# A change to a kernel

A Trainium2 kernel in raw Bass. Each change is traced through the code before it is run; then its result is given, and at the end why.

## The inputs

From the reference program:

~~~python
kernel_name = 'mk_gnn_resnorm_d1_gnn_r8_5393a1'
~~~

The reference program's inputs, by name, type and shape:

~~~text
x: float32 [6250, 128]
src: int32 [206250]
dst: int32 [206250]
edge_attr_32: float32 [206250, 32]
edge_attr_32_n2: float32 [206250, 32]
edge_weight: float32 [206250]
L0_gnn_rad_W1: float32 [32, 128]
L0_gnn_rad_b1: float32 [128]
L0_gnn_rad_W2: float32 [128, 128]
L0_gnn_rad_b2: float32 [128]
L0_gnn_sph_W1: float32 [32, 128]
L0_gnn_sph_b1: float32 [128]
L0_gnn_sph_W2: float32 [128, 128]
L0_gnn_sph_b2: float32 [128]
L0_gnn_Wq: float32 [128, 128]
L0_gnn_Wk: float32 [128, 128]
L0_gnn_Wv: float32 [128, 128]
~~~

## The kernel

This version passes the check below. Parts that the changes do not touch are left out, as marked.

~~~python
import concourse.bass as bass
from concourse import mybir
from contextlib import ExitStack
D = 128
H = 8
HD = 16
R = 32
G = 512
TG = G // 128
W = 32
NPART = 3
QW = 128 // NPART
BS, BA, LOADED = 4, 4, 32
RS, RA = 40, 44
USE_S, USE_A = 3, 4
def rows_upto(g, rate):
    return rate * g // 4
def registers(rate, block, others=0):
    most = max(rows_upto(b + block, rate) - rows_upto(b, rate) for b in range(0, 4, block))
    return -(-(others + most) // 4) * 4
QL = 2
LS, LA = registers(RS, BS, QL), registers(RA, BA)
def row_tiles(n_groups, rate, lag, taken):
    at, u, done = [], 0, 0
    while True:
        while rows_upto(done, rate) < 128 * (u + 1):
            done += 1
        fit = [g for g in (*range(done + lag, n_groups - 1), *range(done + lag - 1, done, -1))
               if g < n_groups - 1 and g not in taken]
        if not fit:
            return at
        at.append(fit[0])
        u += 1
def row_plan(n_groups):
    at_s = row_tiles(n_groups, RS, USE_S, ())
    at_a = row_tiles(n_groups, RA, USE_A, at_s)
    return at_s, at_a
NORM_LAG, NORM_GAP = 3, 8
GUESS, NEWTON = float(0x5F3759DF), 11
def norm_plan(n_nodes, n_edges, n_groups):
    at, g = [], 0
    for c in range(n_nodes // 128):
        g = max(-(-(c + 1) * 128 * n_edges // (n_nodes * G)) + NORM_LAG, g + NORM_GAP)
        if g > n_groups - 12 and g != n_groups - 4:
            break
        at.append(g)
    return at
def groups(n_edges):
    ng = -(-n_edges // G)
    return ng + (-ng) % 4
def gnn_program(nc, n_edges, xT, xN, srcT, dstT, dstB, dst0, dstQ, cutT, rowS, rowA, ef, w1, b1, w2r, w2s, b2r, b2s, wq, wk, wv, cst, lim, out):
# ... lines 52 to 55 left out
    ALU = mybir.AluOpType
    ACT = mybir.ActivationFunctionType
    AX = mybir.AxisListType
    N = xT.shape[1]
    NG = dst0.shape[0]
    T = NG * TG
    NC = -(-N // 128)
    NW = -(-N // W)
    NQ = -(-(NW * W + QW + 1) // 128) * 128
    NF = N // 128
    TAIL = N - NF * 128
    CUT = TAIL // 16 * 16
    NE = -(-n_edges // G)
    SE = TG * min(16, NG // 2)
    NP = -(-NE // 2)
    NQP = -(-NE // 4)
    assert NQ < 32768 and N >= 128
    KS, ES, DS, QS, HS, MS, OS, WS = 15, 3, 2, 4, 4, 4, 3, 6
    HX = min(7, NE - 1, SE // TG, -(-NC // 4) - 2)
# ... lines 75 to 78 left out
    KT = TG - 1
    at_n = norm_plan(N, n_edges, NE)
    use_n = {g: c for c, g in enumerate(at_n)}
    NN = len(at_n)
    LC = max(0, NE - 6)
    late = [c for c, g in enumerate(at_n) if g > NE - 12]
    left = list(range(NN, NC))
    NL = len(left)
    batches = [left[i:i + 4] for i in range(0, NL, 4)]
    assert len(batches) <= 8 and len(late) <= 1
    def gathered(g):
        return KT if g in use_s or g in use_a else TG
    kvtab = nc.dram_tensor("kvtab", [NC * 128, 2 * D], f32, kind="Internal").ap()
    qtab = nc.dram_tensor("qtab", [NQ, NPART * D], bf16, kind="Internal").ap()
    dst16 = nc.dram_tensor("dst16", [NG, G], i16, kind="Internal").ap()
    u8 = mybir.dt.uint8
    KVROW, QROW, QBYTES = 4 * 2 * D, 2 * NPART * D, 128 * 2 * D
# ... lines 96 to 99 left out
    with ctx:
        def sb(name, shape, dt):
            return ctx.enter_context(nc.sbuf_tensor(name, shape, dt))
        def sem(name):
            return nc.alloc_semaphore(name)
        sp, pool, act, dve, pe = nc.sync, nc.gpsimd, nc.scalar, nc.vector, nc.tensor
        hidden = ctx.enter_context(nc.psum_tensor("hidden", [128, 4, 512], f32))
        HB = [hidden[:, i, :] for i in range(4)]
        bank = HB + [ctx.enter_context(nc.psum_tensor(f"bank{i}", [128, 512], f32)) for i in range(4, 8)]
        WB = bank[4:6]
        QB = bank[6]
        SB = bank[7]
        accT = sb("accT", [128, NQ], f32)
        srcS = sb("srcS", [128, T], i32)
        cutS = sb("cutS", [128, T], f32)
        rel = sb("rel", [128, T], f32)
        basep = sb("basep", [128, NG], f32)
        basei = sb("basei", [1, NG], i32)
        baseq = sb("baseq", [1, 2], i32)
        npass = sb("npass", [1, 1], i32)
        cS = sb("cS", [128, 1 + W + 3 + 256 + W], f32)
        pidx = cS[:, 0:1]
        iota = cS[:, 1:1 + W]
        pmask = cS[0:3, 1 + W:4 + W]
        centre = cS[:, 4 + W:4 + W + 128]
        fold = cS[:, 4 + W + 256:4 + W + 256 + W]
        eye = cS[:, 4 + W + 128:4 + W + 256]
        W1 = sb("W1", [128, D], f32)
        W2r = sb("W2r", [D, D], f32)
        W2s = sb("W2s", [D, D], f32)
        B1 = sb("B1", [D, 2], f32)
        b2p = sb("b2p", [3, 512], bf16)
        b2f = sb("b2f", [128, D], f32)
        coef = sb("coef", [128, 2, 2 * TG * H], f32)
        ones3 = sb("ones3", [3, 128], bf16)
# ... lines 135 to 140 left out
        step = sb("step", [128, 1], f32)
        sq = sb("sq", [128, max(1, NL), D], f32)
        kvh = sb("kvh", [128, HX * TG, 2 * D], f32)
        assert BS == 4 and (NE - 1) % 4 >= 2
        rowsS = sb("rowsS", [NG // 4, LS], i32)
        rowsA = sb("rowsA", [NG // 4, 4 // BA * LA], i32)
# ... lines 147 to 154 left out
        warm = sb("warm", [128, 1], f32)
        first = sem("m_first")
        m_kv = [sem(f"m_kv{i}") for i in range(KS)]
        m_ef = [sem(f"m_ef{i}") for i in range(ES)]
        m_db = [sem(f"m_db{i}") for i in range(DS)]
        m_qw = [sem(f"m_qw{i}") for i in range(QS)]
        m_l1, m_si, m_w, m_q, m_ot, m_oh = [
            sem(f"m_{n}") for n in ("l1", "si", "w", "q", "ot", "oh")]
        m_t1, m_t2, m_rd, m_al, m_msg, m_sc, m_acc, m_up = [
            sem(f"m_{n}") for n in ("t1", "t2", "rd", "al", "msg", "sc", "acc", "up")]
        m_part, m_fold, m_bias = sem("m_part"), sem("m_fold"), sem("m_bias")
        m_cut = sem("m_cut")
        m_half, m_qc = sem("m_half"), sem("m_qc")
        m_sq, m_nw, m_y = sem("m_sq"), sem("m_nw"), sem("m_y")
        m_sd, m_rr = sem("m_sd"), sem("m_rr")
        f_t, f_sq, f_sd, f_rs, f_y = [sem(f"f_{n}") for n in ("t", "sq", "sd", "rs", "y")]
        m_out = [sem(f"m_out{i}") for i in range(2)]
        m_kvS = [sem(f"m_kvS{i}") for i in range(2)]
        m_kvA = [sem(f"m_kvA{i}") for i in range(2)]
        last = sem("m_last")
        sems = range(first.num, last.num + 1)
        f_out = sem("f_out")
        with ExitStack() as pre:
            def psb(name, shape, dt):
                return pre.enter_context(nc.sbuf_tensor(name, shape, dt))
            assert T <= ES * 2 * G and T <= DS * 4 * G
            dsti = eft[:, :, :, :].rearrange("p k a g -> p (k a g)")[:, 0:T].bitcast(i32)
            db16 = dbt[:, :, :, :].rearrange("p b a g -> p (b a g)")[:, 0:T]
            dbi = cutS[:, :].bitcast(i32)
            d0i = psb("d0i", [128, NG], i32)
            WA = psb("WA", [D, 3 * D], f32)
            KN, QN = 2 * KS, 5
            qx = psb("qx", [128, QN, 4, NPART, D], bf16)
            def kvs(b, n):
                return kvt[:, b % KN // 2, 2 * (b % 2):2 * (b % 2) + n, :]
            def qs(b):
                return qx[:, b % QN, :, :, :]
# ... lines 192 to 215 left out
            NK = -(-NC // 2)
            NQB = -(-NC // 4)
            XC = 1024
            cuts = [0, 256] + list(range(XC, N, XC))
            s_xt = [sem(f"s_xt{i}") for i in range(len(cuts))]
            def flat(t):
                return t.rearrange("n g -> (n g)").rearrange("(p c) -> p c", p=128)
            sp.dma_start(WA[:, 0:D], wk).then_inc(s_wkv, 16)
            sp.dma_start(WA[:, D:2 * D], wv).then_inc(s_wkv, 16)
            for i, c in enumerate(cuts):
                e = cuts[i + 1] if i + 1 < len(cuts) else N
                sp.dma_start(accT[:, c:e], xT[:, c:e]).then_inc(s_xt[i], 16)
            sp.dma_start(WA[:, 2 * D:3 * D], wq).then_inc(s_wq, 16)
            act.dma_start(srcS[:, 0:SE], srcT[:, 0:SE]).then_inc(s_src, 16)
# ... lines 230 to 236 left out
            act.dma_start(dsti[:, :], dstT).then_inc(s_dst, 16)
            pool.memset(accT[:, N:NQ], 0.0).then_inc(s_set, 1)
            pool.memset(ones[:, :], 1.0).then_inc(s_set, 1)
            pool.memset(ones3[:, :], 1.0).then_inc(s_set, 1)
# ... lines 241 to 249 left out
            def pair(c):
                lo = c // 2 * 2
                return lo * 128, min(2, NC - lo)
            def nodes(c):
                lo, k = pair(c)
                return accT[:, lo:lo + k * 128].rearrange("p (m a) -> p a m", a=k)[:, c % 2, :]
            def xload(c):
                lo, k = pair(c)
                return max(i for i, a in enumerate(cuts) if a <= min(lo + k * 128 - 1, N - 1))
# ... lines 259 to 261 left out
            for c in range(NC):
# ... lines 263 to 272 left out
                if c == NC * 11 // 16:
                    pe.wait_ge(s_bad, 1)
                    pe.matmul(SB[:, 0:1], ones[:, :], mm[:, 4:5], start=True, stop=True).then_inc(s_badp, 1)
            act.wait_ge(s_eps, 1)
            act.activation(warm[:, :], eps[:, :], ACT.Silu)
            for b in range(NK):
# ... lines 279 to 282 left out
                act.activation(kvs(b, n), HB[b % 3][:, 0:n * 256].rearrange("p (a f) -> p a f", a=n),
                               ACT.Copy).then_inc(s_kvc, 1)
            dch = [0]
            def link(ins):
                dch[0] += 1
                ins.then_inc(s_d, 1)
                dve.wait_ge(s_d, dch[0])
            def grouped(t):
                return t.rearrange("p (g t) -> p g t", t=TG)
            def spread(t):
                return t[:, :].rearrange("p (g a) -> p g a", a=1).broadcast_to([128, NG, TG])
            def pairs(t):
                return t[:, 0:NG].rearrange("p (u k) -> p u k", k=2)
            def first_of_pair(t):
                return pairs(t)[:, :, 0:1].broadcast_to([128, NG // 2, 2])
# ... lines 298 to 315 left out
            link(dve.tensor_scalar(mm[0:1, 8:9], mm[0:1, 7:8], 0.0, None, ALU.is_lt))
            dve.tensor_tensor(mm[0:1, 4:5], mm[0:1, 4:5], mm[0:1, 8:9], ALU.add).then_inc(s_bad, 1)
            dve.tensor_tensor(b2f[:, :], b2w[:, 0:D], b2w[:, D:2 * D], ALU.add).then_inc(s_w1, 1)
            bs, br_, bt = b2w[0:3, 2 * D:3 * D], b2w[0:3, 3 * D:4 * D], b2t[:, :]
            link(dve.tensor_tensor(bs, b2w[0:3, 0:D], b2w[0:3, D:2 * D], ALU.add))
# ... lines 321 to 337 left out
            dve.tensor_tensor(grouped(rel[:, :]), grouped(dsti[:, :]), spread(base), ALU.subtract).then_inc(s_win, 1)
            dve.tensor_scalar(pairs(basep), first_of_pair(base), pidx, None, ALU.add).then_inc(s_win, 1)
            dve.tensor_copy(basei[:, :], base[0:1, :]).then_inc(s_win, 1)
            dve.tensor_scalar(baseq[:, :], base[0:1, 0:2], float(QROW), None, ALU.mult).then_inc(s_win, 1)
            nkv, nqo = [0] * KN, [0] * QN
# ... lines 343 to 352 left out
            def features(q, signal):
                sp.dma_start(eft[:, q % ES, :, :], ef[2 * q:2 * q + 2, :, :].rearrange("a p g -> p a g")
                             ).then_inc(signal, 16)
            def destinations(b, signal):
                sp.dma_start(dbt[:, b % DS, :, :].rearrange("p a g -> p (a g)"),
                             dst16[4 * b:4 * b + 4, :].rearrange("(o a) g -> o (a g)", o=1)
                             .broadcast_to([128, 4 * G])).then_inc(signal, 16)
            def features_landed(q):
                return 16 * sum(i % ES == q % ES for i in range(1, q + 1))
            def destinations_landed(b):
                return 16 * sum(i % DS == b % DS for i in range(1, b + 1))
            XB = [HB[3], QB]
            PB = [(HB[0], HB[1]), (HB[2], SB)]
            def turn(h):
                pe.wait_ge(s_xg[h], 16 * TG)
                if h >= 2:
                    pe.wait_ge(s_xc, h - 1)
                for t in range(TG):
                    m = pe.matmul(XB[h % 2][:, t * 128:(t + 1) * 128], kvh[:, h * TG + t, 0:D], eye,
                                  start=True, stop=True)
                m.then_inc(s_xp, 1)
            def project(h):
                pe.wait_ge(s_xc, h + 1)
                if h >= 2:
                    pe.wait_ge(s_ha, h - 1)
                    pe.wait_ge(s_hd, h - 1)
                for t in range(TG):
                    m = pe.matmul(PB[h % 2][t // 2][:, (t % 2) * 256:(t % 2 + 1) * 256],
                                  xgT[:, h % 2, t * 128:(t + 1) * 128], WA[:, 0:2 * D], start=True, stop=True)
                    if t % 2 == 1:
                        m.then_inc(s_hp, 1)
# ... lines 384 to 398 left out
            def qpart(b, i):
                return qs(b)[:, 0:min(4, NC - 4 * b), i, :]
            def qleft(t, b):
                return t[:, b % 2, 0:min(4, NC - 4 * b), :]
            def qfull(b):
                n = min(4, NC - 4 * b)
                return WB[b % 2][:, 0:n * D].rearrange("p (a f) -> p a f", a=n)
            for b in range(NQB + 1):
                if b - 1 in at_x:
                    h = at_x.index(b - 1)
                    act.wait_ge(s_xp, h + 1)
                    if h >= 2:
                        act.wait_ge(s_hp, 2 * (h - 1))
                    act.activation(xgT[:, h % 2, :], XB[h % 2][:, :], ACT.Copy).then_inc(s_xc, 1)
                if b < NQB:
                    act.wait_ge(s_qp, b + 1)
                    if b >= QN:
                        act.wait_ge(s_qo[b % QN], 16 * (b // QN))
                    act.activation(qpart(b, 0), qfull(b), ACT.Copy).then_inc(s_q1, 1)
                if b >= 1:
                    act.wait_ge(s_r0, b)
                    act.activation(qpart(b - 1, 1), qleft(t1, b - 1), ACT.Copy).then_inc(s_q2, 1)
                if b == NQB // 2:
                    for i in range(KN):
                        act.wait_ge(s_kvo[i], nkv[i])
                if b - 3 in at_x:
                    h = at_x.index(b - 3)
                    act.wait_ge(s_hp, 2 * h + 1)
                    act.activation(kvh[:, h * TG:h * TG + 2, :], PB[h % 2][0][:, :].rearrange("p (a f) -> p a f", a=2),
                                   ACT.Copy).then_inc(s_ha, 1)
            for b in range(NQB + 1):
                if b < NQB:
# ... lines 431 to 488 left out
            for eng in (act, dve):
                eng.wait_ge(s_zo, 16 * len(range(NC * 128, NQ, 128)))
                for i in range(QN):
                    eng.wait_ge(s_qo[i], nqo[i])
# ... lines 493 to 501 left out
            pe.wait_ge(s_ha, HX)
            pe.wait_ge(s_hd, HX)
            pe.wait_ge(s_xc, HX)
            sp.wait_ge(s_win, 4)
            pe.wait_ge(s_w1, 5)
            act.wait_ge(s_w1, 5)
            pe.wait_ge(s_par, n_par)
            dve.wait_ge(s_set, 3)
        oh = sb("oh", [128, WS, TG, W], f32)
        part = sb("part", [128, 2, D], f32)
        partn = sb("partn", [128, 2, 2 * D], f32)
        hs = sb("hs", [128, HS, 2, G], f32)
        t2 = sb("t2", [128, TG, D], f32)
        msg = sb("msg", [128, MS, TG, D], f32)
        dve_base = [dve.alloc_register(f"dve_base{i}") for i in range(4)]
        sp_block = [sp.alloc_register(f"sp_block{i}") for i in range(LS)]
        sp_base, sp_row = sp_block[0:QL], sp_block[QL:LS]
        act_row = [act.alloc_register(f"act_row{i}") for i in range(LA)]
        with nc.Fori(0, passes):
            def start_of(reg, last):
                return bass.RuntimeValue.of_register_unchecked(reg, min_val=0, max_val=last)
            def kv_row(reg):
                return kv_bytes[bass.ds(start_of(reg, (N - 1) * KVROW), KVROW)].rearrange("(o f) -> o f", o=1)
            def sp_load(g):
                for a in range(0, LS, LOADED):
                    e = min(LS, a + LOADED)
                    sp.load(sp_block[a:e], rowsS[g // 4:g // 4 + 1, a:e])
            def sp_rows(g):
                for r in range(rows_upto(g, RS), rows_upto(g + 1, RS)):
                    u, p = r // 128, r % 128
                    if u < len(at_s):
                        if p == 0 and u >= 2:
                            sp.wait_ge(m_msg, at_s[u - 2] + 1)
                        sp.dma_start(kvS[p:p + 1, u % 2, :].bitcast(u8), kv_row(sp_row[r - rows_upto(g // BS * BS, RS)])
                                     ).then_inc(m_kvS[u % 2], 16)
            def query_rows(u, reg):
                if u >= QS:
                    sp.wait_ge(m_q, 2 * (u - QS) + 2)
                at = start_of(reg, NQ * QROW - QBYTES)
                sp.dma_start(qwt[:, u % QS, :].bitcast(u8),
                             q_bytes[bass.ds(at, QBYTES)].rearrange("(n f) -> n f", n=128)
                             ).then_inc(m_qw[u % QS], 16)
            def store(c):
                sp.wait_ge(m_y, c + 1)
                sp.dma_start(out[c * 128:(c + 1) * 128, :], partn[:, c % 2, D:2 * D]).then_inc(m_out[c % 2], 16)
            def rows(b):
                return sq[:, 4 * b:4 * b + len(batches[b]), :]
            def columns(b):
                return slice(batches[b][0], batches[b][-1] + 1)
            for i in range(QN):
                sp.wait_ge(s_qo[i], nqo[i])
            sp.wait_ge(s_zo, 16 * len(range(NC * 128, NQ, 128)))
            sp.load(sp_base, baseq[0:1, 0:QL])
            query_rows(0, sp_base[0])
            features(1, m_ef[1])
            for g in range(NE):
                if g % BS == 0:
                    sp_load(g)
                if g % 2 == 0 and g + 2 < NE:
                    query_rows(g // 2 + 1, sp_base[g // 2 % 2])
                b, q = g // 4 + 1, g // 4 + 2
                if b < NQP and (g == 0 or g % 4 == 2 and b >= 2):
                    if b >= DS:
                        sp.wait_ge(m_ot, 4 * (b - DS + 1))
                    destinations(b, m_db[b % DS])
                if g % 4 == 3 and q < NQP:
                    if q >= ES:
                        sp.wait_ge(m_l1, 8 * (q - ES + 1))
# ... lines 570 to 594 left out
            for i in range(2):
                sp.wait_ge(m_out[i], 16 * len(range(i, NN, 2)))
            for g in range(HX, NE):
                if g == SE // TG:
# ... lines 599 to 606 left out
            def l1(p):
                q = p // 2
                if q == 0:
                    pe.wait_ge(s_ef0, 16)
                else:
                    pe.wait_ge(m_ef[q % ES], features_landed(q))
                for i in range(2 * min(2, NE - 2 * p)):
                    if p >= 1:
                        pe.wait_ge(m_si, 2 * (p - 1) + i % 2 + 1)
                    pe.matmul(HB[i][:, :], W1[32 * i:32 * i + 32, :], eft[32 * i:32 * i + 32, q % ES, p % 2, :],
                              start=True, stop=True).then_inc(m_l1, 1)
            def gq(g):
                if g == 0:
                    pe.wait_ge(s_q3, NQB)
                    pe.wait_ge(s_tab, 48)
                if g >= 1:
                    pe.wait_ge(m_t2, g)
                pe.wait_ge(m_qw[g // 2 % QS], 16 * (g // 2 // QS + 1))
                pe.wait_ge(m_ot, g + 1)
                for t in range(TG):
                    m = pe.matmul(QB[:, t * D:(t + 1) * D], ot[:, g % OS, t * 128:(t + 1) * 128],
                                  qwt[:, g // 2 % QS, :], start=True, stop=True)
                m.then_inc(m_q, 1)
            def l2(g):
                pe.wait_ge(m_si, 2 * (g // 2) + 2)
                if g >= 2:
                    pe.wait_ge(m_bias, g - 1)
                for j, w2 in ((0, W2r), (1, W2s)):
                    for t in range(TG):
                        m = pe.matmul(WB[g % 2][:, t * D:(t + 1) * D], hs[:, g % HS, j, t * 128:(t + 1) * 128],
                                      w2[:, :], start=(g < 2 and j == 0 and t == 0), stop=(g >= 2 and j == 1),
                                      skip_group_check=True)
                if g < 2:
                    m = pe.matmul(WB[g % 2][:, :], ones3[:, :], b2p[:, :], start=False, stop=True,
                                  skip_group_check=True)
                m.then_inc(m_w, 1)
            def strips(g):
                return HB[NE - 1 - g] if g >= NE - 3 else SB
            def scat(g):
                pe.wait_ge(m_msg, g + 1)
                if g >= NE - 3:
                    pe.wait_ge(m_si, 2 * NP)
                elif g >= 1:
                    pe.wait_ge(m_acc, g)
                for t in range(TG):
                    m = pe.matmul(strips(g)[32 * t:32 * t + W, 0:D], oh[:, g % WS, t, :], msg[:, g % MS, t, :],
                                  start=True, stop=True)
                if g in use_n:
                    c = use_n[g]
                    m = pe.matmul(strips(g)[:, D:2 * D], accT[:, c * 128:(c + 1) * 128], centre,
                                  start=True, stop=True)
                m.then_inc(m_sc, 1)
            def scat_whole(g):
                pe.wait_ge(m_oh, g + 2)
                pe.wait_ge(m_half, 1)
                for t in range(TG):
                    if t == TG // 2:
                        pe.wait_ge(m_msg, g + 1)
                    m = pe.matmul(strips(g)[:, 2 * D:2 * D + W], msg[:, g % MS, t, :], oh[:, g % WS, t, :],
                                  start=(t == 0), stop=(t == TG - 1))
                m.then_inc(m_sc, 1)
            def parts(g):
                if g in use_n:
                    return partn[:, use_n[g] % 2, 0:D]
                return part[:, g % 2, :]
            def fold_tiles(g):
                pe.wait_ge(m_part, g + 1)
                pe.matmul(strips(g)[:, 2 * D:2 * D + W], parts(g), fold,
                          start=True, stop=True).then_inc(m_fold, 1)
            l1(0)
            for g in range(NE):
                if 3 <= g < NE - 2:
                    scat(g - 3)
                l2(g)
                if g == NE - 2:
                    scat(g - 3)
                    gq(g)
                if g == NE - 1:
                    gq(g)
                    scat(g - 3)
                if g >= 3:
                    fold_tiles(g - 3)
                if g < NE - 2:
                    gq(g)
                if g % 2 == 0 and g // 2 + 1 < NP:
                    l1(g // 2 + 1)
            scat(NE - 3)
            scat(NE - 2)
            fold_tiles(NE - 3)
            fold_tiles(NE - 2)
            scat_whole(NE - 1)
            pe.wait_ge(m_acc, NE)
            for b, cs in enumerate(batches):
                for j, c in enumerate(cs):
                    m = pe.matmul(bank[b][:, j * D:(j + 1) * D], accT[:, c * 128:(c + 1) * 128], centre,
                                  start=True, stop=True)
                m.then_inc(f_t, 1)
            def tiles(t):
                return t.rearrange("p (t f) -> p t f", t=TG)
            qlast = t1[:, NE % 2, :, :]
            def silu(p):
                n = min(2, NE - 2 * p)
                if p == 0:
                    act.wait_ge(s_tab, 48)
                if 2 * p + n > HS:
                    act.wait_ge(m_w, 2 * p + n - HS)
                act.wait_ge(m_l1, 4 * p + 2 * n)
                for j in range(2):
                    act.activation(hs[:, 2 * p % HS:2 * p % HS + n, j, :],
                                   hidden[:, 0:2 * n, :].rearrange("p (a j) f -> p a j f", j=2)[:, :, j, :],
                                   ACT.Silu, bias=B1[:, j:j + 1]).then_inc(m_si, 1)
            def bias(g):
                act.wait_ge(m_t1, g - 1)
                act.activation(tiles(WB[g % 2][:, :]),
                               b2f[:, :].rearrange("p (a f) -> p a f", a=1).broadcast_to([128, TG, D]),
                               ACT.Copy).then_inc(m_bias, 1)
            def act_rows_upto(g):
                return rows_upto(g, RA)
            def act_rows(g):
                for at, a, e in ((0, 0, min(LA, LOADED)), (2, LOADED, LA)):
                    if g % BA == at and a < e:
                        act.load(act_row[a:e], rowsA[g // BA:g // BA + 1, a:e])
                for r in range(act_rows_upto(g), act_rows_upto(g + 1)):
                    u, p = r // 128, r % 128
                    if u < len(at_a):
                        if p == 0 and u >= 2:
                            act.wait_ge(m_msg, at_a[u - 2] + 1)
                        act.dma_start(kvA[p:p + 1, u % 2, :].bitcast(u8), kv_row(act_row[r - rows_upto(g // BA * BA, RA)])
                                      ).then_inc(m_kvA[u % 2], 16)
            def square(c):
                g = at_n[c]
                act.wait_ge(m_part, g + 1)
                if c >= 1:
                    act.wait_ge(m_sq, c)
                act.activation(sq[:, 0, :], partn[:, c % 2, D:2 * D], ACT.Square, scale=D ** -0.5,
                               accum_out=ss[:, c:c + 1]).then_inc(m_sq, 1)
            def scale(c):
                act.wait_ge(m_nw, NEWTON * (c + 1))
                scale_by(c)
            def scale_by(c):
                act.activation(partn[:, c % 2, D:2 * D], partn[:, c % 2, D:2 * D], ACT.Copy,
                               scale=rs[:, c:c + 1]).then_inc(m_y, 1)
            def late_collect(g):
                act.wait_ge(m_sc, g + 1)
                if g >= 2:
                    act.wait_ge(m_fold, g - 1)
                if g in use_n:
                    c = use_n[g]
                    if c >= 2:
                        act.wait_ge(m_out[c % 2], 16 * (c // 2))
                    act.activation(partn[:, c % 2, :], strips(g)[:, 0:2 * D], ACT.Copy).then_inc(m_part, 1)
                else:
                    act.activation(part[:, g % 2, :], strips(g)[:, 0:D], ACT.Copy).then_inc(m_part, 1)
            for g in range(NE + 12):
                if g < NE and g % 2 == 0:
                    silu(g // 2)
                if 2 <= g < NE:
                    bias(g)
                if g - 5 in use_n and use_n[g - 5] not in late:
                    square(use_n[g - 5])
                if g - 12 in use_n and use_n[g - 12] not in late:
                    scale(use_n[g - 12])
                if g < NE:
                    act_rows(g)
                if g == min(3, NE - 1):
                    act.dma_start(cutS[:, SE:T], cutT[:, SE:T]).then_inc(m_cut, 16)
                if LC <= g - 4 < NE - 1:
                    late_collect(g - 4)
                if g == NE - 1:
                    act.activation(rooted[:, :], eps[:, :], ACT.Sqrt)
                    act.wait_ge(m_q, NE)
                    act.wait_ge(m_t2, NE - 1)
                    act.activation(qlast[:, :, :], tiles(QB[:, :]), ACT.Copy).then_inc(m_qc, 1)
                if g - 5 in use_n and use_n[g - 5] in late:
                    c = use_n[g - 5]
                    square(c)
                    act.wait_ge(m_sq, c + 1)
                    act.activation(var[:, c:c + 1], ss[:, c:c + 1], ACT.Sqrt, bias=eps[:, :]).then_inc(m_sd, 1)
                if g - 12 in use_n and use_n[g - 12] in late:
                    act.wait_ge(m_rr, 1)
                    scale_by(use_n[g - 12])
            for b, cs in enumerate(batches):
                act.wait_ge(f_t, b + 1)
                for j, c in enumerate(cs):
                    m = act.activation(rows(b)[:, j, :], bank[b][:, j * D:(j + 1) * D], ACT.Square,
                                       accum_out=ss[:, c:c + 1])
                m.then_inc(f_sq, 1)
                act.wait_ge(f_sq, b + 1)
                act.activation(var[:, columns(b)], ss[:, columns(b)], ACT.Sqrt, bias=eps[:, :],
                               scale=1.0 / D).then_inc(f_sd, 1)
            for b, cs in enumerate(batches):
                if cs[-1] == NF and CUT:
# ... lines 799 to 802 left out
            def window_T(g):
                b = g // 4
                if b == 0:
                    dve.wait_ge(s_db0, 16)
                else:
                    dve.wait_ge(m_db[b % DS], destinations_landed(b))
                if g >= OS:
                    dve.wait_ge(m_q, g - OS + 1)
                dve.tensor_scalar(ot[:, g % OS, :], dbt[:, b % DS, g % 4, :], basep[:, g:g + 1], None,
                                  ALU.is_equal).then_inc(m_ot, 1)
            def window(g):
                if g >= WS:
                    dve.wait_ge(m_sc, g - WS + 1)
                dve.tensor_tensor(oh[:, g % WS, :, :],
                                  iota.rearrange("p (a w) -> p a w", a=1).broadcast_to([128, TG, W]),
                                  rel[:, g * TG:(g + 1) * TG].rearrange("p (t a) -> p t a", a=1)
                                  .broadcast_to([128, TG, W]), ALU.is_equal).then_inc(m_oh, 1)
            def weigh_window(g):
                dve.wait_ge(m_oh, g + 1)
                dve.tensor_tensor(oh[:, g % WS, :, :], oh[:, g % WS, :, :],
                                  cutS[:, g * TG:(g + 1) * TG].rearrange("p (t a) -> p t a", a=1)
                                  .broadcast_to([128, TG, W]), ALU.mult).then_inc(m_oh, 1)
            def windows_upto(g):
                return min(NE, g + 1 + min(2, max(0, g - (NE - 8) + 1)))
            def collect(g):
                dve.wait_ge(m_sc, g + 1)
                if g >= 2:
                    dve.wait_ge(m_fold, g - 1)
                if g in use_n:
                    c = use_n[g]
                    if c >= 2:
                        dve.wait_ge(m_out[c % 2], 16 * (c // 2))
                    dve.tensor_copy(partn[:, c % 2, :], strips(g)[:, 0:2 * D]).then_inc(m_part, 1)
                else:
                    dve.tensor_copy(part[:, g % 2, :], strips(g)[:, 0:D]).then_inc(m_part, 1)
            def first_guess(c):
                v, r = var[:, c:c + 1], rs[:, c:c + 1]
                dve.wait_ge(m_sq, c + 1)
                dve.tensor_scalar(v, ss[:, c:c + 1], 1e-5, None, ALU.add).then_inc(m_nw, 1)
                dve.wait_ge(m_nw, NEWTON * c + 1)
                dve.tensor_scalar(r.bitcast(i32), v.bitcast(i32), -0.5, GUESS, ALU.mult, ALU.add).then_inc(m_nw, 1)
            def refine(c, i):
                v, r = var[:, c:c + 1], rs[:, c:c + 1]
                n = NEWTON * c + 2 + 3 * i
                dve.wait_ge(m_nw, n)
                dve.tensor_scalar(step[:, :], r, r, v, ALU.mult, ALU.mult).then_inc(m_nw, 1)
                dve.wait_ge(m_nw, n + 1)
                dve.tensor_scalar(step[:, :], step[:, :], -0.5, 1.5, ALU.mult, ALU.add).then_inc(m_nw, 1)
                dve.wait_ge(m_nw, n + 2)
                dve.tensor_scalar(r, r, step[:, :], None, ALU.mult).then_inc(m_nw, 1)
            def accumulate(g):
                if g % 4 == 0:
                    dve.load(dve_base, basei[0:1, g:g + 4])
                at = dve.snap(dve_base[g % 4], min_val=0, max_val=NQ - W)
                dve.wait_ge(m_fold, g + 1)
                if g >= 1:
                    dve.wait_ge(m_acc, g)
                dve.tensor_tensor(accT[:, bass.ds(at, W)], accT[:, bass.ds(at, W)], strips(g)[:, 2 * D:2 * D + W],
                                  ALU.add).then_inc(m_acc, 1)
            def accumulate_whole(g):
                if g % 4 == 0:
                    dve.load(dve_base, basei[0:1, g:g + 4])
                at = dve.snap(dve_base[g % 4], min_val=0, max_val=NQ - W)
                dve.wait_ge(m_acc, g)
                dve.wait_ge(m_sc, g + 1)
                dve.scalar_tensor_tensor(accT[:, bass.ds(at, W)], strips(g)[:, 2 * D:2 * D + W], 1.0 / 64,
                                         accT[:, bass.ds(at, W)], ALU.mult, ALU.add).then_inc(m_acc, 1)
            def kv_rows(g):
                if g < HX:
                    return kvh[:, g * TG:(g + 1) * TG, :]
                return kvt[:, (g - HX) % KS, :, :]
            def kv_parts(g):
                rows = kv_rows(g)
                if g in use_s:
                    return (0, KT, rows[:, 0:KT, :]), (KT, TG, kvS[:, use_s[g] % 2:use_s[g] % 2 + 1, :])
                if g in use_a:
                    return (0, KT, rows[:, 0:KT, :]), (KT, TG, kvA[:, use_a[g] % 2:use_a[g] % 2 + 1, :])
                return ((0, TG, rows),)
            def alpha(g):
                return coef[:, g % 2, 0:TG * H]
            def cut_alpha(g):
                return coef[:, g % 2, TG * H:2 * TG * H]
# ... lines 885 to 887 left out
            for g in range(NE - 1):
# ... lines 889 to 901 left out
                if 3 <= g < NE - 2:
                    accumulate(g - 3)
                if g + 2 < NE:
                    window_T(g + 2)
                if g - 5 in use_n:
                    first_guess(use_n[g - 5])
                for i in range(3):
                    if g - 6 - i in use_n:
                        refine(use_n[g - 6 - i], i)
                dve.wait_ge(m_t1, g + 1)
                dve.wait_ge(m_q, g + 1)
                dve.tensor_tensor(t2[:, :, :], tiles(QB[:, :]), t1[:, s, :, :], ALU.mult).then_inc(m_t2, 1)
                dve.wait_ge(m_t2, g + 1)
                dve.tensor_reduce(alpha(g),
                                  t2[:, :, :].rearrange("p t (h d) -> p (t h) d", h=H),
                                  AX.X, ALU.add).then_inc(m_rd, 1)
                for k in range(windows_upto(g - 1) if g else 0, windows_upto(g)):
                    window(k)
                if 0 <= g - 2 < LC:
                    collect(g - 2)
                if g >= NE - 2:
                    accumulate(g - 3)
                if g == SE // TG:
                    dve.wait_ge(m_cut, 16)
                dve.wait_ge(m_rd, g + 1)
                dve.tensor_tensor(cut_alpha(g).rearrange("p (t h) -> p t h", h=H),
                                  alpha(g).rearrange("p (t h) -> p t h", h=H),
                                  cutS[:, g * TG:(g + 1) * TG].rearrange("p (t a) -> p t a", a=1)
                                  .broadcast_to([128, TG, H]), ALU.mult).then_inc(m_al, 1)
                dve.wait_ge(m_al, g + 1)
                for a, b, kv in kv_parts(g):
                    m = dve.tensor_tensor(msg[:, g % MS, a:b, :].rearrange("p t (h d) -> p t h d", h=H),
                                          kv[:, :, D:2 * D].rearrange("p t (h d) -> p t h d", h=H),
                                          cut_alpha(g)[:, a * H:b * H].rearrange("p (t h a) -> p t h a", h=H, a=1)
                                          .broadcast_to([128, b - a, H, HD]), ALU.mult)
                m.then_inc(m_msg, 1)
            def head_sums(g, a, b):
                return dve.tensor_reduce(alpha(g)[:, a * H:b * H],
                                         t2[:, a:b, :].rearrange("p t (h d) -> p (t h) d", h=H), AX.X, ALU.add)
            def weighted(g, a, b):
                return dve.tensor_tensor(msg[:, g % MS, a:b, :].rearrange("p t (h d) -> p t h d", h=H),
                                         kv_rows(g)[:, a:b, D:2 * D].rearrange("p t (h d) -> p t h d", h=H),
                                         alpha(g)[:, a * H:b * H].rearrange("p (t h a) -> p t h a", h=H, a=1)
                                         .broadcast_to([128, b - a, H, HD]), ALU.mult)
# ... lines 946 to 949 left out
            dve.tensor_tensor(wq, wq, qlast, ALU.mult).then_inc(m_t1, 1)
            accumulate(NE - 4)
            dve.wait_ge(m_t1, g + 1)
            dve.wait_ge(m_kv[(g - HX) % KS], 16 * sum(gathered(i) for i in range(HX + (g - HX) % KS, g + 1, KS)))
# ... lines 954 to 957 left out
            weighted(g, 0, TG // 2).then_inc(m_half, 1)
            head_sums(g, TG // 2, TG).then_inc(m_rd, 1)
            dve.wait_ge(m_rd, g + 2)
            weighted(g, TG // 2, TG).then_inc(m_msg, 1)
            accumulate(NE - 3)
            accumulate(NE - 2)
            for c in late:
                dve.wait_ge(m_sd, 1)
                dve.reciprocal(rs[:, c:c + 1], var[:, c:c + 1]).then_inc(m_rr, 1)
            accumulate_whole(NE - 1)
            dve.wait_ge(m_acc, NE)
            for b, cs in enumerate(batches):
                n = len(cs)
                dve.wait_ge(f_sd, b + 1)
                dve.reciprocal(rs[:, columns(b)], var[:, columns(b)]).then_inc(f_rs, 1)
                dve.wait_ge(f_rs, b + 1)
                dve.tensor_tensor(rows(b), bank[b][:, 0:n * D].rearrange("p (a f) -> p a f", a=n),
                                  rs[:, columns(b)].rearrange("p (c a) -> p c a", a=1).broadcast_to([128, n, D]),
                                  ALU.mult).then_inc(f_y, 1)
            last_start = 4 * ((NE - 1) // 4)
            pool.wait_ge(m_ot, NE)
            pool.tensor_scalar(basep[:, :], basep[:, :], float(W), None, ALU.add).then_inc(m_up, 1)
            pool.wait_ge(m_oh, NE)
            pool.tensor_scalar(rel[:, :], rel[:, :], -float(W), None, ALU.add).then_inc(m_up, 1)
            pool.wait_ge(m_up, 1)
            pool.wait_ge(m_q, NE)
            pool.wait_ge(m_acc, last_start + 1)
            pool.tensor_scalar(basei[:, :], basei[:, :], float(W), None, ALU.add).then_inc(m_up, 1)
            pool.tensor_scalar(baseq[:, :], basep[0:1, 0:2], float(QROW), None, ALU.mult).then_inc(m_up, 1)
            pool.tensor_scalar(rowsS[:, 0:QL], rowsS[:, 0:QL], float(W * QROW), None, ALU.add).then_inc(m_up, 1)
            pool.wait_ge(m_up, 5)
            for i in range(KS):
# ... lines 990 to 994 left out
def kernel(x, src, dst, edge_attr_32, edge_attr_32_n2, edge_weight, L0_gnn_rad_W1, L0_gnn_rad_b1, L0_gnn_rad_W2,
           L0_gnn_rad_b2, L0_gnn_sph_W1, L0_gnn_sph_b1, L0_gnn_sph_W2, L0_gnn_sph_b2, L0_gnn_Wq, L0_gnn_Wk, L0_gnn_Wv):
    import numpy as np
    import concourse.bacc as bacc
    from concourse.bass_utils import run_bass_kernel_spmd
    n_nodes, n_edges = x.shape[0], src.shape[0]
    ng = groups(n_edges)
    pad = ng * G - n_edges
    def arr(a):
        return np.ascontiguousarray(a)
    def edge_cols(a, mode):
        a = np.pad(arr(a), (0, pad), mode=mode)
        return arr(a.reshape(ng * TG, 128).T)
    def feat(a):
        a = np.pad(arr(a), ((0, pad), (0, 0)))
        return a.reshape(ng, G, R).transpose(0, 2, 1)
    cst = np.zeros((128, 1 + W + 3 + 256 + W), np.float32)
    cst[:, 0] = np.arange(128) // NPART
    cst[:, 1:1 + W] = np.arange(W)
    cst[0:3, 1 + W:4 + W] = np.eye(3)
    cst[:, 4 + W:4 + W + 128] = np.eye(128) - 1.0 / D
    cst[:, 4 + W + 128:4 + W + 256] = np.eye(128)
    cst[:, 4 + W + 256:] = np.tile(np.eye(W), (128 // W, 1)) / 64.0
    w1 = np.concatenate([arr(L0_gnn_rad_W1), arr(L0_gnn_sph_W1)] * 2, 0)
    dst_pad = np.pad(arr(dst), (0, pad), mode="edge")
    src_tiles = np.pad(arr(src), (0, pad)).reshape(ng, TG, 128)
    def row_table(at, rate, block, others=0):
        flat = np.zeros(rows_upto(ng, rate), src_tiles.dtype)
        flat[:128 * len(at)] = src_tiles[at, TG - 1].reshape(-1)
        table = np.zeros((ng // block, registers(rate, block, others)), src_tiles.dtype)
        for b in range(ng // block):
            rows = flat[rows_upto(b * block, rate):rows_upto((b + 1) * block, rate)]
            table[b, others:others + len(rows)] = rows
        return table.reshape(ng // 4, -1)
    def norm_limits(n_nodes, n_edges, ng):
        limit = np.zeros((1, ng), np.float32)
        for c, g in enumerate(norm_plan(n_nodes, n_edges, -(-n_edges // G))):
            limit[0, g:] = 128 * (c + 1)
        return limit
# ... lines 1034 to 1051 left out
    args = {n: nc.dram_tensor(f"in_{n}", a.shape, mybir.dt.from_np(a.dtype), kind="ExternalInput").ap()
            for n, a in data.items()}
    out = nc.dram_tensor("out_0", (n_nodes, D), mybir.dt.float32, kind="ExternalOutput").ap()
# ... lines 1055 to 1058 left out
~~~

## The check

Each version is built for the chip and then run in the instruction-level simulator with its race detector on. The run must end, and the outputs must be finite and agree with the reference within bounds. A version can fail by a data race, a semaphore race, a deadlock, NaN or inf, wrong values, a read of memory that it has not written, or a refusal by the build. The simulator fills memory that was never written with NaN and refuses most reads of bytes that still belong to an earlier tile. The race detector takes semaphore waits and drains, with what follows from them, as order. Queue order serves between TensorE's matmuls and transposes, except in the row-tile case below; on another engine it does not order a compute instruction's write after an earlier compute instruction's read, whatever the distance. It also counts as data races, when nothing orders them, two engines on one PSUM bank and 32-partition quadrant, reads included; two matmuls from different row tiles of one tiling mode into one bank and quadrant; and two Pool instructions in which different Q7 cores both read or both write the same 16 partitions, the cores being counted from each operand's start partition. A wait on an engine's compute instruction covers its earlier compute instructions. Most reads of SBUF or PSUM bytes last written under another tensor's name are refused, padding included.

## Change 1, to the kernel above

~~~diff
--- before.py
+++ after.py
@@ -117,12 +117,11 @@
         basei = sb("basei", [1, NG], i32)
         baseq = sb("baseq", [1, 2], i32)
         npass = sb("npass", [1, 1], i32)
-        cS = sb("cS", [128, 1 + W + 3 + 256 + W], f32)
+        cS = sb("cS", [128, 1 + W + 3 + 256], f32)
         pidx = cS[:, 0:1]
         iota = cS[:, 1:1 + W]
         pmask = cS[0:3, 1 + W:4 + W]
         centre = cS[:, 4 + W:4 + W + 128]
-        fold = cS[:, 4 + W + 256:4 + W + 256 + W]
         eye = cS[:, 4 + W + 128:4 + W + 256]
         W1 = sb("W1", [128, D], f32)
         W2r = sb("W2r", [D, D], f32)
@@ -162,7 +161,7 @@
             sem(f"m_{n}") for n in ("l1", "si", "w", "q", "ot", "oh")]
         m_t1, m_t2, m_rd, m_al, m_msg, m_sc, m_acc, m_up = [
             sem(f"m_{n}") for n in ("t1", "t2", "rd", "al", "msg", "sc", "acc", "up")]
-        m_part, m_fold, m_bias = sem("m_part"), sem("m_fold"), sem("m_bias")
+        m_part, m_bias = sem("m_part"), sem("m_bias")
         m_cut = sem("m_cut")
         m_half, m_qc = sem("m_half"), sem("m_qc")
         m_sq, m_nw, m_y = sem("m_sq"), sem("m_nw"), sem("m_y")
@@ -508,8 +507,7 @@
             pe.wait_ge(s_par, n_par)
             dve.wait_ge(s_set, 3)
         oh = sb("oh", [128, WS, TG, W], f32)
-        part = sb("part", [128, 2, D], f32)
-        partn = sb("partn", [128, 2, 2 * D], f32)
+        partn = sb("partn", [128, 2, D], f32)
         hs = sb("hs", [128, HS, 2, G], f32)
         t2 = sb("t2", [128, TG, D], f32)
         msg = sb("msg", [128, MS, TG, D], f32)
@@ -543,7 +541,7 @@
                              ).then_inc(m_qw[u % QS], 16)
             def store(c):
                 sp.wait_ge(m_y, c + 1)
-                sp.dma_start(out[c * 128:(c + 1) * 128, :], partn[:, c % 2, D:2 * D]).then_inc(m_out[c % 2], 16)
+                sp.dma_start(out[c * 128:(c + 1) * 128, :], partn[:, c % 2, :]).then_inc(m_out[c % 2], 16)
             def rows(b):
                 return sq[:, 4 * b:4 * b + len(batches[b]), :]
             def columns(b):
@@ -642,6 +640,8 @@
                 m.then_inc(m_w, 1)
             def strips(g):
                 return HB[NE - 1 - g] if g >= NE - 3 else SB
+            def sums(g):
+                return strips(g)[:, 2 * D:2 * D + W]
             def scat(g):
                 pe.wait_ge(m_msg, g + 1)
                 if g >= NE - 3:
@@ -649,8 +649,8 @@
                 elif g >= 1:
                     pe.wait_ge(m_acc, g)
                 for t in range(TG):
-                    m = pe.matmul(strips(g)[32 * t:32 * t + W, 0:D], oh[:, g % WS, t, :], msg[:, g % MS, t, :],
-                                  start=True, stop=True)
+                    m = pe.matmul(sums(g), msg[:, g % MS, t, :], oh[:, g % WS, t, :],
+                                  start=(t == 0), stop=(t == TG - 1))
                 if g in use_n:
                     c = use_n[g]
                     m = pe.matmul(strips(g)[:, D:2 * D], accT[:, c * 128:(c + 1) * 128], centre,
@@ -662,17 +662,9 @@
                 for t in range(TG):
                     if t == TG // 2:
                         pe.wait_ge(m_msg, g + 1)
-                    m = pe.matmul(strips(g)[:, 2 * D:2 * D + W], msg[:, g % MS, t, :], oh[:, g % WS, t, :],
+                    m = pe.matmul(sums(g), msg[:, g % MS, t, :], oh[:, g % WS, t, :],
                                   start=(t == 0), stop=(t == TG - 1))
                 m.then_inc(m_sc, 1)
-            def parts(g):
-                if g in use_n:
-                    return partn[:, use_n[g] % 2, 0:D]
-                return part[:, g % 2, :]
-            def fold_tiles(g):
-                pe.wait_ge(m_part, g + 1)
-                pe.matmul(strips(g)[:, 2 * D:2 * D + W], parts(g), fold,
-                          start=True, stop=True).then_inc(m_fold, 1)
             l1(0)
             for g in range(NE):
                 if 3 <= g < NE - 2:
@@ -684,16 +676,12 @@
                 if g == NE - 1:
                     gq(g)
                     scat(g - 3)
-                if g >= 3:
-                    fold_tiles(g - 3)
                 if g < NE - 2:
                     gq(g)
                 if g % 2 == 0 and g // 2 + 1 < NP:
                     l1(g // 2 + 1)
             scat(NE - 3)
             scat(NE - 2)
-            fold_tiles(NE - 3)
-            fold_tiles(NE - 2)
             scat_whole(NE - 1)
             pe.wait_ge(m_acc, NE)
             for b, cs in enumerate(batches):
@@ -734,29 +722,23 @@
                         act.dma_start(kvA[p:p + 1, u % 2, :].bitcast(u8), kv_row(act_row[r - rows_upto(g // BA * BA, RA)])
                                       ).then_inc(m_kvA[u % 2], 16)
             def square(c):
-                g = at_n[c]
-                act.wait_ge(m_part, g + 1)
+                act.wait_ge(m_part, c + 1)
                 if c >= 1:
                     act.wait_ge(m_sq, c)
-                act.activation(sq[:, 0, :], partn[:, c % 2, D:2 * D], ACT.Square, scale=D ** -0.5,
+                act.activation(sq[:, 0, :], partn[:, c % 2, :], ACT.Square, scale=D ** -0.5,
                                accum_out=ss[:, c:c + 1]).then_inc(m_sq, 1)
             def scale(c):
                 act.wait_ge(m_nw, NEWTON * (c + 1))
                 scale_by(c)
             def scale_by(c):
-                act.activation(partn[:, c % 2, D:2 * D], partn[:, c % 2, D:2 * D], ACT.Copy,
+                act.activation(partn[:, c % 2, :], partn[:, c % 2, :], ACT.Copy,
                                scale=rs[:, c:c + 1]).then_inc(m_y, 1)
             def late_collect(g):
+                c = use_n[g]
                 act.wait_ge(m_sc, g + 1)
-                if g >= 2:
-                    act.wait_ge(m_fold, g - 1)
-                if g in use_n:
-                    c = use_n[g]
-                    if c >= 2:
-                        act.wait_ge(m_out[c % 2], 16 * (c // 2))
-                    act.activation(partn[:, c % 2, :], strips(g)[:, 0:2 * D], ACT.Copy).then_inc(m_part, 1)
-                else:
-                    act.activation(part[:, g % 2, :], strips(g)[:, 0:D], ACT.Copy).then_inc(m_part, 1)
+                if c >= 2:
+                    act.wait_ge(m_out[c % 2], 16 * (c // 2))
+                act.activation(partn[:, c % 2, :], strips(g)[:, D:2 * D], ACT.Copy).then_inc(m_part, 1)
             for g in range(NE + 12):
                 if g < NE and g % 2 == 0:
                     silu(g // 2)
@@ -770,7 +752,7 @@
                     act_rows(g)
                 if g == min(3, NE - 1):
                     act.dma_start(cutS[:, SE:T], cutT[:, SE:T]).then_inc(m_cut, 16)
-                if LC <= g - 4 < NE - 1:
+                if g - 4 in use_n and g - 4 >= LC:
                     late_collect(g - 4)
                 if g == NE - 1:
                     act.activation(rooted[:, :], eps[:, :], ACT.Sqrt)
@@ -825,16 +807,11 @@
             def windows_upto(g):
                 return min(NE, g + 1 + min(2, max(0, g - (NE - 8) + 1)))
             def collect(g):
+                c = use_n[g]
                 dve.wait_ge(m_sc, g + 1)
-                if g >= 2:
-                    dve.wait_ge(m_fold, g - 1)
-                if g in use_n:
-                    c = use_n[g]
-                    if c >= 2:
-                        dve.wait_ge(m_out[c % 2], 16 * (c // 2))
-                    dve.tensor_copy(partn[:, c % 2, :], strips(g)[:, 0:2 * D]).then_inc(m_part, 1)
-                else:
-                    dve.tensor_copy(part[:, g % 2, :], strips(g)[:, 0:D]).then_inc(m_part, 1)
+                if c >= 2:
+                    dve.wait_ge(m_out[c % 2], 16 * (c // 2))
+                dve.tensor_copy(partn[:, c % 2, :], strips(g)[:, D:2 * D]).then_inc(m_part, 1)
             def first_guess(c):
                 v, r = var[:, c:c + 1], rs[:, c:c + 1]
                 dve.wait_ge(m_sq, c + 1)
@@ -854,17 +831,11 @@
                 if g % 4 == 0:
                     dve.load(dve_base, basei[0:1, g:g + 4])
                 at = dve.snap(dve_base[g % 4], min_val=0, max_val=NQ - W)
-                dve.wait_ge(m_fold, g + 1)
                 if g >= 1:
                     dve.wait_ge(m_acc, g)
-                dve.tensor_tensor(accT[:, bass.ds(at, W)], accT[:, bass.ds(at, W)], strips(g)[:, 2 * D:2 * D + W],
-                                  ALU.add).then_inc(m_acc, 1)
-            def accumulate_whole(g):
-                if g % 4 == 0:
-                    dve.load(dve_base, basei[0:1, g:g + 4])
-                at = dve.snap(dve_base[g % 4], min_val=0, max_val=NQ - W)
-                dve.wait_ge(m_acc, g)
                 dve.wait_ge(m_sc, g + 1)
+                if g in use_n and g >= LC:
+                    dve.wait_ge(m_part, use_n[g] + 1)
                 dve.scalar_tensor_tensor(accT[:, bass.ds(at, W)], strips(g)[:, 2 * D:2 * D + W], 1.0 / 64,
                                          accT[:, bass.ds(at, W)], ALU.mult, ALU.add).then_inc(m_acc, 1)
             def kv_rows(g):
@@ -917,7 +888,7 @@
                                   AX.X, ALU.add).then_inc(m_rd, 1)
                 for k in range(windows_upto(g - 1) if g else 0, windows_upto(g)):
                     window(k)
-                if 0 <= g - 2 < LC:
+                if g - 2 in use_n and g - 2 < LC:
                     collect(g - 2)
                 if g >= NE - 2:
                     accumulate(g - 3)
@@ -964,7 +935,7 @@
             for c in late:
                 dve.wait_ge(m_sd, 1)
                 dve.reciprocal(rs[:, c:c + 1], var[:, c:c + 1]).then_inc(m_rr, 1)
-            accumulate_whole(NE - 1)
+            accumulate(NE - 1)
             dve.wait_ge(m_acc, NE)
             for b, cs in enumerate(batches):
                 n = len(cs)
@@ -1008,13 +979,12 @@
     def feat(a):
         a = np.pad(arr(a), ((0, pad), (0, 0)))
         return a.reshape(ng, G, R).transpose(0, 2, 1)
-    cst = np.zeros((128, 1 + W + 3 + 256 + W), np.float32)
+    cst = np.zeros((128, 1 + W + 3 + 256), np.float32)
     cst[:, 0] = np.arange(128) // NPART
     cst[:, 1:1 + W] = np.arange(W)
     cst[0:3, 1 + W:4 + W] = np.eye(3)
     cst[:, 4 + W:4 + W + 128] = np.eye(128) - 1.0 / D
     cst[:, 4 + W + 128:4 + W + 256] = np.eye(128)
-    cst[:, 4 + W + 256:] = np.tile(np.eye(W), (128 // W, 1)) / 64.0
     w1 = np.concatenate([arr(L0_gnn_rad_W1), arr(L0_gnn_sph_W1)] * 2, 0)
     dst_pad = np.pad(arr(dst), (0, pad), mode="edge")
     src_tiles = np.pad(arr(src), (0, pad)).reshape(ng, TG, 128)
~~~

### Trace

1. The diff, hunk by hunk.
- `cS` loses W columns (324 to 292); the view `fold` goes.
- Semaphore `m_fold` is removed.
- `part` is removed; `partn` shrinks to [128, 2, D].
- `store` reads `partn[:, c % 2, :]`.
- New `sums(g)`: columns 256:288 of `strips(g)`.
- `scat` accumulates four matmuls into `sums(g)` with `msg` stationary and `oh` moving.
- `scat_whole` uses the name `sums`.
- `parts`, `fold_tiles` and their calls go, with the PE wait on `m_part`.
- `square`, `scale_by`: new `partn` slices; `square` waits `m_part >= c + 1`.
- `late_collect`, `collect`: only for g in `use_n`, copying columns D:2D; the `m_fold` waits go.
- `accumulate` merges with `accumulate_whole`: waits on `m_acc`, `m_sc`, and `m_part` for late groups; factor 1/64.
- Host `cst` loses the fold block.

2. Shapes and values. `msg[:, g % MS, t, :]` is [128 edges, 128 features], `oh[:, g % WS, t, :]` is [128, 32], so the output is [128 features, 32], matching `accT[:, bass.ds(at, W)]`. The old path gave the sum over t of oh_t.T @ msg_t, transposed by `fold` and divided by 64. The new path gives the sum over t of msg_t.T @ oh_t, times `1.0 / 64` in `scalar_tensor_tensor`. These agree. That instruction has one PSUM input and one SBUF input, which VectorE allows. `cS` and `cst` are both 1+32+3+256 = 292 wide, and `eye` ends at 4+32+256 = 292. The load of `cS` is left out (partly left out: kernel).

3. Written-bits. In `scat`, t = 0 has `start=True`, t = 1..3 add. For g in `use_n` the centring matmul then writes columns 128:256 with `start=True`. The Trainium skill, "PSUM — Partial Sum Buffer", states that such a matmul clears bits over the bank but leaves data, and that matmuls complete in program order. The group in 256:288 is finished by then, and the next `scat` begins with `start=True` again. All matmuls in `scat` use 128 rows, so their row tiles do not differ. The sums survive.

4. Count of `m_part`. It now rises once per norm tile. `norm_plan` gives rising g; all but a possible last one satisfy g <= NE-12 < LC = NE-6 and go through DVE `collect`; the late one is g = NE-4 >= LC and goes through ACT. So tile c brings the count to c+1, as `square(c)` expects. For the late tile L, is ACT's increment ordered after DVE's earlier ones? `late_collect` waits `m_sc >= NE-3`; `scat(NE-4)` waited `m_acc >= NE-4`, that is `accumulate(NE-5)`, which DVE issues after every `collect(g <= NE-12)`. That chain orders the increments.

5. SB, PE write after DVE read, ordinary group. `scat(g)` has `pe.wait_ge(m_acc, g)`, met by `accumulate(g-1)`. `collect(g-1)` is issued in DVE trip g+1; `accumulate(g-1)` in trip g+2 or later. A wait on an engine's compute instruction covers its earlier compute instructions, so both DVE reads of SB precede `scat(g)`. Example g = 5: `scat(5)` needs `m_acc >= 5` from `accumulate(4)` in trip 7, after any `collect(4)` in trip 6. Reads after writes: both `collect(g)` and `accumulate(g)` wait `m_sc >= g + 1`.

6. The late group NE-4. `strips(NE-4)` is SB. ACT reads 128:256, DVE reads 256:288 of that bank: two engines on one bank. The new line `dve.wait_ge(m_part, use_n[g] + 1)` under `g >= LC` puts `accumulate(NE-4)` after ACT's copy. PE's next use of SB: `scat(NE-3)`, `scat(NE-2)`, `scat_whole` write HB[2], HB[1], HB[0]; the batch matmuls follow `pe.wait_ge(m_acc, NE)`. No pair is left unordered there. For the three HB groups, ACT's last reads are the `silu` activations, and `pe.wait_ge(m_si, 2 * NP)` in `scat(NE-3)` precedes all three; none of these groups is in `use_n`.

7. Centring matmul reading `accT`. It follows `pe.wait_ge(m_acc, g)` and precedes `accumulate(g)` through `m_sc`. Previously `accumulate(g)` reached it through `m_fold`; the direct wait replaces that.

8. Reuse of `partn`. `collect` for c >= 2 waits `m_out[c % 2] >= 16 * (c // 2)`, the store of c-2, which waited `m_y`, from `scale_by(c-2)`, after `square(c-2)` on ACT through `m_sq` and `m_nw`. The old extra reader, the fold matmul, is gone with its `m_fold` wait. First read of `partn` (`square`) follows the copy by `m_part`.

9. Reuse of `msg`, whose order may have rested on removed waits. With MS = 4, DVE trip g writes the slot that `scat(g-4)` read. In trips 3 <= g < NE-2, `accumulate(g-3)` waits `m_sc >= g-2`, which covers `scat(g-4)`. The printed DVE loop ends at g = NE-2: there `accumulate(NE-5)` precedes the message write and waits `m_sc >= NE-4`, covering `scat(NE-6)`. In the tail, `accumulate(NE-4)` waits `m_sc >= NE-3` before `weighted` writes slot (NE-1) % 4, read by `scat(NE-5)`. `window(g)` keeps its own `m_sc >= g - WS + 1`.

10. Does PE read `oh` after it is written? `scat(g)` waits `m_msg >= g+1`; `window(g)` is issued in trip g or earlier, before the message instruction, so it is covered.

11. Deadlock. DVE trip g, `accumulate(g-3)` needs `scat(g-3)`, first in PE trip g, needing `m_msg >= g-2` and `m_acc >= g-3`, both from earlier DVE trips. `collect(g-2)` in DVE trip g needs `scat(g-2)` at the head of PE trip g+1, needing `m_acc >= g-2` from `accumulate(g-3)`, issued earlier in trip g; PE trip g's `gq(g)` needs `m_t2 >= g`, from trip g-1. At the end: `scat(NE-5)` sits after `l2(NE-2)` and before `gq(NE-2)`; `accumulate(NE-5)` comes late in DVE trip NE-2; `scat(NE-4)` follows `gq(NE-1)` and needs it. `accumulate(NE-4)` needs `late_collect(NE-4)` in ACT trip NE; ACT trip NE-1 needs `m_t1 >= NE-2`, `m_q >= NE`, `m_t2 >= NE-1`, all produced before DVE's tail. PE has lost waits only. ACT lost `late_collect(NE-6)`, `(NE-5)`, `(NE-3)`, `(NE-2)` with their `m_sc` and `m_fold` waits; its neighbours `bias`, `silu`, the `qlast` copy and `square` carry their own waits on `m_t1`, `m_w`, `m_l1`, `m_q`, `m_t2`, `m_part`. `qlast` in `t1` slot NE % 2 was read by the `t2` product of trip NE-2, covered by `m_t2 >= NE-1`. No cycle appears.

12. End of a pass. `sems` is formed from `first.num` to `last.num`, so it shrinks with `m_fold`. The clearing code and any use of removed names in lines 570-594, 885-901 and 990-994 are not printed. In the printed lines every `m_part` increment meets a later wait in `square`, and `m_sc` reaches NE under `accumulate(NE-1)`.

13. Weighing. Values, PSUM bits, counts and slot reuse all close on printed lines. The riskiest new access is DVE's read of `sums(NE-4)` in SB beside ACT's `late_collect` on the same bank, closed by `dve.wait_ge(m_part, use_n[g] + 1)`. The remaining exposure lies in unprinted lines. The forecast is a pass.

Verdict before the run: it passes the check (chance of passing: 85 in 100).

### Result

The version passed the check. It also gave the right result on a Trainium2 chip.

## Why change 1 passed

A near version failed with a data race:

~~~text
PsumBankConflict: PSUM bank conflict (core 0): DVE READ(bank7) and the earlier Activation READ(bank7) both use PSUM bank 7, partitions 0-31, and nothing orders them: the earlier instruction is Activation instruction #5330 and engine DVE is only synchronized with Activation instructions through #5328.
Prior Instruction I-28555 : ACT Activation wait:S[m_out1]>=368 out=[dt.float32@partn_set+128:[[256, 128], [1, 128]]] in=[dt.float32@bank7_set+128:[[512, 128], [1, 128]], 0, 1, 0] func=ActivationFunctionType.Copy  update:S[m_part]++1
[cut]
~~~

From that version to this one:

~~~diff
--- before.py
+++ after.py
@@ -835,4 +835,6 @@
                     dve.wait_ge(m_acc, g)
                 dve.wait_ge(m_sc, g + 1)
+                if g in use_n and g >= LC:
+                    dve.wait_ge(m_part, use_n[g] + 1)
                 dve.scalar_tensor_tensor(accT[:, bass.ds(at, W)], strips(g)[:, 2 * D:2 * D + W], 1.0 / 64,
                                          accT[:, bass.ds(at, W)], ALU.mult, ALU.add).then_inc(m_acc, 1)
~~~

The weak place is the late norm group, g = NE-4, where `strips(g)` is `SB`, bank 7. ACT's `late_collect` reads `strips(g)[:, D:2 * D]` and DVE's `accumulate` reads `strips(g)[:, 2 * D:2 * D + W]`; `m_sc >= g + 1` releases both together. The rule comes from the check and from the Trainium skill, "PSUM — Partial Sum Buffer": two engines on one bank and quadrant collide, read against read and at disjoint columns too. The message agrees.

In the earlier kernel the order ran from ACT's copy through `m_part`, `fold_tiles` and `m_fold` to `accumulate`. The change removes that chain, and `dve.wait_ge(m_part, use_n[g] + 1)` under `g in use_n and g >= LC` replaces it. `m_part` now counts norm tiles, so that value is reached only by ACT's copy. Earlier groups use `collect` on DVE, so one engine does both reads.

The near version lacks those two lines. I-28555 is `late_collect`: a Copy from `bank7_set+128` into `partn_set+128`, raising `m_part`. Its wait `m_out1 >= 368` is 16 × 23 on slot 1, so c = 47. The DVE instruction is cut from the message; it is likely `accumulate(NE - 4)`, which there waits only on `m_acc` and `m_sc`. The near version on a chip: not run.

The trace in hindsight. Step 6 decided it, naming the ACT and DVE reads of `SB` and the `m_part` wait that orders them; step 4 supplied the count c+1 behind that wait. Step 11's claim that the `t2` product of trip NE-2 read `qlast`'s slot rested on `s`, which is defined in left-out lines. Steps 2 and 12 flagged the unprinted `cS` load, clearing code and possible uses of removed names; the pass settles these for this run. The near version's message shows that a late tile exists at these inputs, so the wait is live.

To carry over. When a change removes an intermediate stage and its semaphore between two readers of a PSUM bank, list every group in which the readers are on different engines and find the wait that now orders them. Disjoint columns and read-only access give no protection within one bank and quadrant.
